# A change to a kernel

A Trainium2 kernel in raw Bass for eight cores. Each change is traced through the code before it is run; then its result is given, and at the end why.

## The inputs

From the reference program:

~~~python
kernel_name = 'mk_xattn_ffn_d2_seqx_r4_23f0f0'
~~~

The reference program's inputs, by name, type and shape, before any split over the cores:

~~~text
x: float32 [2, 1024, 256]
ctx_1024: float32 [2, 64, 256]
L0_xattn_Wq: float32 [256, 512]
L0_xattn_Wk: float32 [256, 512]
L0_xattn_Wv: float32 [256, 512]
L0_xattn_Wo: float32 [512, 256]
L0_xattn_bo: float32 [256]
L0_ffn_W1: float32 [8, 1024, 256]
L0_ffn_b1: float32 [8, 1024]
L0_ffn_W2: float32 [8, 256, 1024]
L0_ffn_b2: float32 [8, 256]
L1_xattn_Wq: float32 [256, 256]
L1_xattn_Wk: float32 [256, 256]
L1_xattn_Wv: float32 [256, 256]
L1_xattn_Wo: float32 [256, 256]
L1_ffn_gamma_x: float32 [256]
L1_ffn_gamma_slot: float32 [256]
L1_ffn_slot_embeds: float32 [8, 128, 256]
L1_ffn_w1: float32 [256, 1024]
L1_ffn_w2: float32 [1024, 256]
~~~

## The kernel

This version passes the check below. Parts that the changes do not touch are left out, as marked.

~~~python
import numpy as np
import concourse.bass as bass
from concourse import mybir
from contextlib import ExitStack
F32 = mybir.dt.float32
F32R = mybir.dt.float32r
ALU = mybir.AluOpType
ACT = mybir.ActivationFunctionType
AXX = mybir.AxisListType.X
CORES = 8
P = 128
BATCH, TOKENS, D = 2, 1024, 256
TILES = TOKENS // P
GROUPS = CORES // BATCH
GT = TOKENS // GROUPS
KT = D // P
KEYS = 64
H0, DH0 = 8, 64
# ... lines 19 to 24 stand in the diff
SLOTS = 1024
SM = SLOTS // P
CS = 2 * P
# ... lines 28 to 72 stand in the diff
PAIR_USERS = [(s[0][0], s[1]) for s in STEPS if s[0] == "T" or s[0] == "L" and s[1] != 3 or s[0] == "L_part" and s[2] == 0]
PAIR_OF = {u: ((n + 1) % 3) for n, u in enumerate(PAIR_USERS)}
PAIR_BEFORE = {u: PAIR_USERS[n - 3] if n >= 3 else None for n, u in enumerate(PAIR_USERS)}
PAIR_BANK = (2, 4, 6)
assert [PAIR_OF[u] for u in (("L", 0), ("L", 1), ("L", 2), ("L", 7), ("T", 6), ("T", 7))] == [1, 2, 0, 1, 2, 0]
PACK = {"ident": P, "ctx": KT * P, "pe": KT * KEYS, "mask_k": P, "mask_v": PC, "gx": KT, "gs": KT, "b1": GROUPS * OC}
def build(nc, x, packed, wq0T, wk0, wv0, wo0, bo, fw, fb2, wkv1T, wqo1T, slot, w1, w2, out):
    es = ExitStack()
    with es:
        base = 1152
        KB = 1024
        def place(name, cols, kb, dt=F32):
            return nc.alloc_sbuf_tensor_at(name, [P, cols], dt, offset=base + int(kb * KB))
        def sem(name):
            return es.enter_context(nc.semaphore(name))
# ... lines 88 to 101 left out
        vw_lo = place("vw_lo", GROUPS * D, 73, F32R)
        vw_f = place("vw_f", GROUPS * D, 73)
# ... lines 104 to 107 left out
        z0 = place("z0", GROUPS * D, 133)
        z = [place(f"z{i}", D, 199 + i) for i in range(2)]
        z_hi = [place(f"z_hi{i}", D, 201 + i, F32R) for i in range(2)]
        z_lo = [place(f"z_lo{i}", D, 203 + i, F32R) for i in range(2)]
        probs = place("probs", 2 * P, 209)
        pT_hi = place("pT_hi", 2 * P, 210, F32R)
        pT_lo = place("pT_lo", 2 * P, 211, F32R)
# ... lines 115 to 122 stand in the diff
        q_lo = [place(f"q_lo{i}", KT * GT, kb, F32R) for i, kb in enumerate((193, 173))]
        o_hi = place("o_hi", KT * GT, 195, F32R)
        o_lo = place("o_lo", KT * GT, 197, F32R)
        lnx, xT_hi, xT_lo = {}, {}, {}
        for ch, kb in zip("ABCD", (205, 207, 212, 205)):
            lnx[ch] = place(f"ln{ch}", 2 * D, kb)
        for ch, kb in zip("ABC", (175, 214, 218)):
            xT_hi[ch] = place(f"xT_hi{ch}", KT * GT, kb, F32R)
            xT_lo[ch] = place(f"xT_lo{ch}", KT * GT, kb + 2, F32R)
        wk0s = place("wk0s", KT * 512, 29)
        wv0s = place("wv0s", KT * 512, 33)
        wq0s = place("wq0s", 4 * D, 37)
        wo0s = place("wo0s", 4 * D, 41)
# ... lines 136 to 146 stand in the diff
        slot_s = place("slot_s", SM * D, 183)
        own_l = place("own_l", SM * GT, 214)
        top = place("top", GT, 163)
        diag = place("diag", GT, 164)
        part_sum = place("part_sum", 4 * GT, 166)
# ... lines 152 to 185 left out
        psum = es.enter_context(nc.psum_tensor("psum", [P, 8 * 512], F32))
        bank = [psum[:, i * 512:(i + 1) * 512] for i in range(8)]
        a_bank = (2, 3, 4, 6)
        vw_bank = (7, 6)
        y_bank = (bank[1], bank[3])
        def pair(u):
            b = 0 if u == ("L", 3) else PAIR_BANK[PAIR_OF[u]]
            return psum[:, b * 512:(b + 2) * 512]
        in_pack, in_k0, in_v0, in_q0, in_o0, in_bo, in_b2, in_kv1, in_qo, in_slot = (
# ... lines 195 to 207 stand in the diff
        xT_psum, xT_hid, xT_lod = sem("xT_psum"), sem("xT_hi_done"), sem("xT_lo_done")
        bn_done, st_ready, fl_done, ve_ready, rs_ready, ln_ready = {}, {}, sem("fl_done"), {}, {}, {}
        for ch in "ABCD":
            bn_done[ch] = sem(f"bn_done{ch}")
            st_ready[ch] = sem(f"st_ready{ch}")
            ve_ready[ch] = sem(f"ve_ready{ch}")
            rs_ready[ch] = sem(f"rs_ready{ch}")
            ln_ready[ch] = sem(f"ln_ready{ch}")
        x_ready = {"B": sem("x1_ready"), "C": sem("x2_ready"), "D": sem("x3_ready")}
        xn_hid, xn_lod = sem("xn_hi_done"), sem("xn_lo_done")
        (sc_psum, mx_done, e_in, e_out, sm_done, rc_done, p_ready, pT_psum, pT_hid, pT_lod, a_out, w_used, c_hid, c_lod, z_prod, z_step,
         z_hid, z_lod, b_out) = (sem(n) for n in (
             "sc_psum", "mx_done", "e_in", "e_out", "sm_done", "rc_done", "p_ready", "pT_psum", "pT_hi_done", "pT_lo_done", "a_out",
             "w_used", "c_hi_done", "c_lo_done", "z_prod", "z_step", "z_hi_done", "z_lo_done", "b_out"))
        (q_psum, q_hid, q_lod, s_psum, s_sig, o_part, o_hid, o_lod, c_out) = (sem(n) for n in (
             "q_psum", "q_hi_done", "q_lo_done", "s_psum", "s_sig", "o_part", "o_hi_done", "o_lo_done", "c_out"))
        (l_own, top_done, top_psum, top_neg, diag_done, spread_psum, own_shift, own_exp, sum_step, sum_psum) = (sem(n) for n in (
            "l_own", "top_done", "top_psum", "top_neg", "diag_done", "spread_psum", "own_shift", "own_exp", "sum_step", "sum_psum"))
        (l_psum, l_max, l_exp, l_rec, l_norm, t_psum, t_hid, t_lod, sl_psum, slT_hid, slT_lod) = (sem(n) for n in (
            "l_psum", "l_max", "l_exp", "l_rec", "l_norm", "t_psum", "t_hi_done", "t_lo_done",
            "sl_psum", "slT_hi_done", "slT_lo_done"))
        (h_psum, g_act, g_hi, g_lo, p_part, pr_hid, pr_lod, e2_hid, e2_lod, y_psum, y_rec, y_ready) = (sem(n) for n in (
# ... lines 230 to 233 left out
        def f(ap):
            return ap.bitcast(F32)
        def split3(outp, lhs, rhs, start, stop):
            nc.tensor.matmul(outp, lhs[0], rhs[1], start=start, stop=False, skip_group_check=True)
            nc.tensor.matmul(outp, lhs[1], rhs[0], start=False, stop=False, skip_group_check=True)
            return nc.tensor.matmul(outp, lhs[0], rhs[0], start=False, stop=stop, skip_group_check=True)
        def both(hi, lo, start, n):
            return hi[:, start:start + n], lo[:, start:start + n]
        def xT_dst(ch, g):
            tiles = (xTD_hi, xTD_lo) if ch == "D" else (xT_hi[ch], xT_lo[ch])
            s = slice(g * GT, (g + 1) * GT) if ch == "D" else slice(0, GT)
# ... lines 245 to 254 stand in the diff
            was = PAIR_BEFORE[u]
            if was is None:
                return
            if was[0] == "L":
                eng.wait_ge(l_own, was[1] + 1)
# ... lines 260 to 263 left out
        def _(sp):
            def load_w(g, k):
                part = slice(k * 4 * D, (k + 1) * 4 * D)
                if g >= 2:
                    sp.wait_ge(w_used, 4 * (g - 2) + k + 1)
                    sp.wait_ge(z_prod, 4 * (g - 2) + k + 1)
                sp.dma_start(w12r[g % 2][:, part], fw[g, k]).then_inc(in_w[g % 2][k], 16)
            def load_x(g):
                sp.dma_start(xg(g), x[g]).then_inc(in_x[g], 16)
            def load_pack():
                sp.dma_start(pack[:, :], packed).then_inc(in_pack, 16)
            def load_q0():
                sp.dma_start(wq0s[:, :], wq0T).then_inc(in_q0, 16)
            def load_b2():
                sp.wait_ge(consts, 3)
                sp.dma_start(z0[0:1, :], fb2).then_inc(in_b2, 16)
            def load_kv1():
                sp.dma_start(wkv1s[:, :], wkv1T).then_inc(in_kv1, 16)
            def load_qo():
# ... lines 283 to 315 stand in the diff
            sp.wait_ge(c_out, GROUPS)
            sp.dma_start(w1_f[:, :], w1).then_inc(in_ew1, 16)
            ov = out.rearrange("(t p) d -> t p d", p=P)
            for u in range(2):
                sp.wait_ge(y_ready, u + 1)
                sp.dma_start(ov[u, :, :], y[u][:, :]).then_inc(out_done, 16)
            sp.wait_ge(out_done, 32)
        @block.gpsimd
        def _(pool):
            g_ = nc.gpsimd
            g_.memset(ones[:, :], 1.0).then_inc(consts, 1)
            g_.memset(vB[:, :], 0.0).then_inc(consts, 1)
            g_.memset(z0[:, :], 0.0).then_inc(consts, 1)
            g_.memset(sc["mhalf"], -0.5).then_inc(consts, 1)
            pool.wait_ge(consts, 4)
            def bias(g, k):
# ... lines 332 to 339 left out
            def bias_sum(g, i):
                if i == 0:
                    pool.wait_ge(z_prod, 4 * g + 4)
                    g_.tensor_tensor(prod[:, 0:4 * D], prod[:, 0:4 * D], prod[:, 4 * D:8 * D], ALU.add).then_inc(z_step, 1)
# ... lines 344 to 353 left out
            def rstd(ch, g):
                if ch != "D":
                    pool.wait_ge(st_ready[ch], 2 * g + 2)
                    g_.tensor_scalar(sc["ve" + ch], sc["mv" + ch][:, 1:4:2], LN_EPS, None, ALU.add).then_inc(ve_ready[ch], 1)
                pool.wait_ge(ve_ready[ch], g + 1)
                g_.tensor_tensor(sc["rs" + ch], sc["ve" + ch], sc["mhalf"][:, 0:2], ALU.pow).then_inc(rs_ready[ch], 1)
            def zsplit(g):
                pool.wait_ge(z_hid, g + 1)
                g_.tensor_tensor(z_lo[g % 2][:, :], z[g % 2][:, :], f(z_hi[g % 2][:, :]), ALU.subtract).then_inc(z_lod, 1)
            def se_scale():
                pool.wait_ge(slot_sq, 2)
                g_.tensor_scalar(sc["ss"], sc["ss"], NORM_EPS ** 2, None, ALU.max).then_inc(slot_rs, 1)
                pool.wait_ge(slot_rs, 1)
                g_.tensor_tensor(sc["rss"], sc["ss"], sc["mhalf"], ALU.pow).then_inc(slot_rs, 1)
                pool.wait_ge(slot_rs, 2)
                g_.tensor_scalar(sc["rss"], sc["rss"], float(D) ** 0.5, None, ALU.mult).then_inc(slot_rs, 1)
                pool.wait_ge(slot_rs, 3)
                for i in range(2):
                    rows = slot_s[:, i * (4 * D):(i + 1) * (4 * D)].rearrange("p (m n) -> p m n", m=4)
                    g_.tensor_tensor(rows, rows, sc["rss"][:, 4 * i:4 * i + 4].unsqueeze(2).to_broadcast([P, 4, D]), ALU.mult).then_inc(slot_ready, 1)
            def normed(ch, g):
                pool.wait_ge(xn_hid, g + 1)
                part = slice(g * 2 * D, (g + 1) * 2 * D)
                g_.tensor_tensor(xn_lo[:, part], lnx["D"][:, :], f(xn_hi[:, part]), ALU.subtract).then_inc(xn_lod, 1)
            def heads_v():
                pool.wait_ge(vw_hid, 1)
                g_.tensor_tensor(vw_lo[:, :], vw_f[:, :], f(vw_hi[:, :]), ALU.subtract).then_inc(vw_lod, 1)
            def wqo():
                pool.wait_ge(wqo_hid, 1)
                g_.tensor_tensor(wqo_lo[:, :], wqo_f[:, :], f(wqo_hi[:, :]), ALU.subtract).then_inc(wqo_lod, 1)
# ... lines 384 to 393 stand in the diff
                pool.wait_ge(sum_step, 1)
# ... lines 395 to 401 stand in the diff
        @block.scalar
        def _(act):
            a_ = nc.scalar
            for dst, src, there in ((wk0s, wk0, in_k0), (wv0s, wv0, in_v0), (wo0s, wo0, in_o0)):
                act.dma_start(dst[:, :], src).then_inc(there, 16)
            act.dma_start(bo_s[:, :], bo.to_broadcast([P, D])).then_inc(in_bo, 16)
            def copy(dst, src, done):
                a_.activation(dst, src, ACT.Copy).then_inc(done, 1)
            xT_used = {"A": sc_psum, "B": b_out, "C": q_psum}
            def xT(ch, g):
# ... lines 412 to 415 left out
            def keys():
# ... lines 417 to 420 left out
            def heads_k():
# ... lines 422 to 426 left out
            def heads_v():
                act.wait_ge(vwf_done, 2)
                copy(vw_hi[:, :], vw_f[:, :], vw_hid)
            def softmax(g):
                act.wait_ge(e_in, g + 1)
                a_.activation(probs[:, :], probs[:, :], ACT.Exp, scale=DH0 ** -0.5).then_inc(e_out, 1)
            def probsT(g):
# ... lines 434 to 437 left out
            def l1_keys():
                act.wait_ge(kc_made, 1)
                copy(kc_hi[:, :], kc_f[:, :], kc_hid)
            def wqo():
                act.wait_ge(in_qo, 16)
                copy(wqo_hi[:, :], wqo_f[:, :], wqo_hid)
            def csplit(g):
# ... lines 445 to 447 left out
                copy(c_hi[g % 2][:, :], bank[5], c_hid)
            def zsplit(g):
# ... lines 450 to 452 left out
                copy(z_hi[g % 2][:, :], z[g % 2][:, :], z_hid)
            def squares(i):
                act.wait_ge(in_slot, 16)
                for m in range(4 * i, 4 * i + 4):
                    last = a_.activation(sq[:, m * D:(m + 1) * D], slot_s[:, m * D:(m + 1) * D], ACT.Square, accum_out=sc["ss"][:, m:m + 1])
                last.then_inc(slot_sq, 1)
            def se(q):
# ... lines 460 to 483 stand in the diff
            def normed(ch, g):
                act.wait_ge(ln_ready["D"], 2 * g + 2)
                copy(xn_hi[:, g * 2 * D:(g + 1) * 2 * D], lnx["D"][:, :], xn_hid)
            def logits(m):
                act.wait_ge(l_max, m + 1)
                if m >= 3:
                    act.wait_ge(t_psum, m - 2)
                a_.activation(ef[m % 3][:, :], pair(("L", m)), ACT.Exp, bias=sc["ncol"][:, m:m + 1],
                              accum_out=sc["zcol"][:, m:m + 1]).then_inc(l_exp, 1)
                copy(own_l[:, m * GT:(m + 1) * GT], pair(("L", m))[:, 0:GT], l_own)
                act.wait_ge(l_rec, m + 1)
                a_.activation(ef[m % 3][:, :], ef[m % 3][:, :], ACT.Copy, scale=sc["rcol"][:, m:m + 1]).then_inc(l_norm, 1)
            def weights_T(m):
# ... lines 497 to 504 left out
            def w1_(i):
                act.wait_ge(in_ew1, 16)
                a_.activation(quarters(w1_hi, i), quarters(w1_f, i), ACT.Copy, scale=packs["gx"][:, i // 2:i // 2 + 1]).then_inc(w1_hid, 1)
            def w2_(i):
                act.wait_ge(in_ew2, 16)
                copy(quarters(w2_hi, i), quarters(w2_f, i), w2_hid)
            def hidden(c, j):
# ... lines 512 to 515 left out
                a_.activation(hf[j % 2][:, :], bank[4 + j % 2], ACT.Gelu).then_inc(g_act, 1)
            def expert(c, j):
                if j == 3:
                    act.wait_ge(p_part, 4 * c + 4)
                    copy(quarters(pr_hi, c), bank[0], pr_hid)
            def spread(i):
                act.wait_ge(own_shift, i + 1)
                half = own_l[:, i * 4 * GT:(i + 1) * 4 * GT]
                a_.activation(half, half, ACT.Exp).then_inc(own_exp, 1)
            def own_split(i):
                act.wait_ge(own_exp, i + 1)
                half = slice(i * 4 * GT, (i + 1) * 4 * GT)
# ... lines 528 to 534 stand in the diff
                    steps[name](*which)
                if (name, *which) == ("softmax", GROUPS - 1):
                    a_.activation(sc["warm"][:, 0:1], ones[:, 0:1], ACT.Sigmoid).then_inc(warmed, 1)
                if (name, *which) == ("S_out", 2):
                    a_.activation(sc["warm"][:, 1:2], ones[:, 0:1], ACT.Gelu).then_inc(warmed, 1)
        @block.vector
        def _(dve):
            v_ = nc.vector
            def low(dst, src, hi, done):
                v_.tensor_tensor(dst, src, f(hi), ALU.subtract).then_inc(done, 1)
            def stats(ch, g):
                if ch == "A":
# ... lines 547 to 551 left out
                for u in range(2):
                    v_.bn_stats(sc["bn" + ch][:, 6 * u:6 * u + 6], xs[:, (2 * g + u) * D:(2 * g + u + 1) * D]).then_inc(bn_done[ch], 1)
            def aggr(ch, g):
# ... lines 555 to 557 left out
                for u in range(2):
                    v_.bn_aggr(sc["mv" + ch][:, 2 * u:2 * u + 2], sc["bn" + ch][:, 6 * u:6 * u + 6]).then_inc(st_ready[ch], 1)
# ... lines 560 to 566 left out
            def normed(ch, g):
# ... lines 568 to 576 left out
            def xT(ch, g):
# ... lines 578 to 582 left out
            def keys():
# ... lines 584 to 586 left out
            def values():
                dve.wait_ge(consts, 2)
                dve.wait_ge(v0_psum, 1)
                for par in range(2):
                    rows = slice(DH0 * par, DH0 * (par + 1))
                    v_.tensor_copy(vB[rows, :].rearrange("p (n r j) -> p n r j", r=2, j=WK)[:, :, par, :],
                                   bank[1][rows, 0:4 * KEYS].rearrange("p (n j) -> p n j", j=WK)).then_inc(vB_done, 1)
            def heads_k():
# ... lines 595 to 602 left out
            def heads_v():
# ... lines 604 to 611 left out
            def scores_max(g):
# ... lines 613 to 616 left out
            def scores(g):
# ... lines 618 to 621 left out
            def softmax_sum(g):
# ... lines 623 to 626 left out
            def softmax_rec(g):
# ... lines 628 to 631 left out
            def softmax(g):
                dve.wait_ge(rc_done, g + 1)
                v_.tensor_tensor(pv, pv, wide(sc["rc"]), ALU.mult).then_inc(p_ready, 1)
            def probsT(g):
                dve.wait_ge(pT_hid, g + 1)
                low(pT_lo[:, :], bank[3][:, 0:2 * P], pT_hi[:, :], pT_lod)
            def attend(g):
                dve.wait_ge(a_out, g + 1)
                residual("B", g, 6)
            def l1_keys():
                dve.wait_ge(l1_psum, 1)
                v_.tensor_tensor(kc_f[:, :].rearrange("p (c h s) -> p c h s", c=KT, h=2),
                                 bank[7][:, 0:KT * KEYS].rearrange("p (c s) -> p c s", c=KT).unsqueeze(2).to_broadcast([P, KT, 2, KEYS]),
                                 packs["mask_k"].rearrange("p (h s) -> p h s", h=2).unsqueeze(1).to_broadcast([P, KT, 2, KEYS]),
                                 ALU.mult).then_inc(kc_made, 1)
                dve.wait_ge(kc_hid, 1)
                low(kc_lo[:, :], kc_f[:, :], kc_hi[:, :], kc_lod)
            def l1_values():
                dve.wait_ge(l1_psum, 2)
                v_.tensor_tensor(vc[:, :].rearrange("p (m n) -> p m n", n=PC), bank[7][:, 0:D].rearrange("p (m n) -> p m n", n=PC),
                                 packs["mask_v"].unsqueeze(1).to_broadcast([P, PAIRS, PC]), ALU.mult).then_inc(vc_made, 1)
            def csplit(g):
                dve.wait_ge(c_hid, g + 1)
                low(c_lo[g % 2][:, :], bank[5], c_hi[g % 2][:, :], c_lod)
            def ffn(g):
                dve.wait_ge(b_out, g + 1)
                residual("C", g, 4)
            def se_scale():
                v_.tensor_tensor(sc["gg"], packs["gx"], packs["gs"], ALU.mult).then_inc(gg_ready, 1)
            def se(q):
# ... lines 662 to 671 stand in the diff
            def val(g, ct):
                dve.wait_ge(o_hid, g + 1)
                low(o_lo[:, :], bank[3], o_hi[:, :], o_lod)
            def proj(g):
                dve.wait_ge(c_out, g + 1)
                residual("D", g, 3)
            def logits(m):
                dve.wait_ge(l_psum, m + 1)
                v_.tensor_reduce(sc["ncol"][:, m:m + 1], pair(("L", m)), AXX, ALU.max, negate=True).then_inc(l_max, 1)
                dve.wait_ge(l_exp, m + 1)
                v_.reciprocal(sc["rcol"][:, m:m + 1], sc["zcol"][:, m:m + 1]).then_inc(l_rec, 1)
            def weights_T(m):
# ... lines 684 to 693 left out
            def hidden(c, j):
# ... lines 695 to 701 left out
            def expert(c, j):
# ... lines 703 to 705 left out
            def own_top():
                dve.wait_ge(l_own, SM)
                v_.tensor_reduce(top[:, :], own_l[:, :].rearrange("p (m n) -> p n m", m=SM), AXX, ALU.max).then_inc(top_done, 1)
            def own_topT():
                dve.wait_ge(top_psum, 1)
                v_.tensor_reduce(sc["nrow"], bank[6][:, 0:GT].rearrange("p (u n) -> p u n", u=2), AXX, ALU.max, negate=True).then_inc(top_neg, 1)
                dve.wait_ge(top_neg, 1)
                for u in range(2):
                    v_.tensor_scalar(diag[:, u * P:(u + 1) * P], ident, sc["nrow"][:, u:u + 1], None, ALU.mult).then_inc(diag_done, 1)
            def spread(i):
                dve.wait_ge(spread_psum, 1)
                half = own_l[:, i * 4 * GT:(i + 1) * 4 * GT].rearrange("p (m n) -> p m n", m=4)
                v_.tensor_tensor(half, half, bank[7][:, 0:GT].unsqueeze(1).to_broadcast([P, 4, GT]), ALU.add).then_inc(own_shift, 1)
            def own_split(i):
                dve.wait_ge(e2_hid, i + 1)
                half = slice(i * 4 * GT, (i + 1) * 4 * GT)
                low(e2T_lo[:, half], own_l[:, half], e2T_hi[:, half], e2_lod)
            def own_sumT():
                dve.wait_ge(sum_psum, 1)
                v_.reciprocal(sc["rrow"], bank[6][:, 0:2]).then_inc(y_rec, 1)
            def finish():
                dve.wait_ge(y_rec, 1)
                for u in range(2):
                    dve.wait_ge(y_psum, u + 1)
                    v_.scalar_tensor_tensor(out=y[u][:, :], in0=y_bank[u][:, 0:D], scalar=sc["rrow"][:, u:u + 1],
# ... lines 731 to 737 stand in the diff
                if name in steps:
                    steps[name](*which)
        @block.tensor
        def _(pe_):
            mm = nc.tensor.matmul
            def xT(ch, g):
# ... lines 744 to 747 left out
                elif n == 1:
# ... lines 749 to 765 left out
            def warm():
# ... lines 767 to 769 left out
            def keys():
# ... lines 771 to 773 left out
            def values():
                pe_.wait_ge(in_v0, 16)
                project_ctx(1, wv0s, v0_psum)
            def heads_k():
                pe_.wait_ge(in_q0, 16)
                pe_.wait_ge(kT0_done, 1)
                for k in range(KT):
                    for h in range(H0):
                        par, i = h % 2, h // 2
                        rows = slice(DH0 * par, DH0 * (par + 1))
# ... lines 784 to 786 left out
            def heads_v():
                pe_.wait_ge(vB_done, 2)
                pe_.wait_ge(in_o0, 16)
                for g in range(GROUPS):
                    if g == 2:
                        pe_.wait_ge(a_lod, 4)
                    for ct in range(4):
                        rows, b = slice(PC * ct, PC * (ct + 1)), (ct * GROUPS + g) * 2 * WK
# ... lines 795 to 798 left out
            def l1_keys():
                pe_.wait_ge(in_kv1, 16)
                pe_.wait_ge(vwf_done, 1)
                for ct in range(KT):
                    for k in range(KT):
                        last = mm(bank[7][:, ct * KEYS:(ct + 1) * KEYS], wkv1s[:, 2 * k * D + ct * P:2 * k * D + (ct + 1) * P], ctx_s[:, k * P:k * P + KEYS],
                                  start=k == 0, stop=k == KT - 1, skip_group_check=True)
                last.then_inc(l1_psum, 1)
            def l1_values():
                pe_.wait_ge(kc_made, 1)
                for k in range(KT):
                    last = mm(bank[7][:, 0:D], ctx_s[:, k * P:(k + 1) * P], wkv1s[:, (2 * k + 1) * D:(2 * k + 2) * D], start=k == 0, stop=k == KT - 1,
                              skip_group_check=True)
                last.then_inc(l1_psum, 1)
            def se(q):
# ... lines 814 to 823 left out
            def scores(g):
# ... lines 825 to 834 left out
            def probsT(g):
# ... lines 836 to 841 left out
            def attend(g):
# ... lines 843 to 850 left out
            def fuse(g, k):
# ... lines 852 to 854 left out
                for c in (2 * k, 2 * k + 1):
                    w1c, w2c = (4 * k + c % 2) * D, (4 * k + 2 + c % 2) * D
                    for m in range(KT):
                        last = mm(bank[5][:, m * D:(m + 1) * D], w12r[g % 2][:, w1c + m * P:w1c + (m + 1) * P],
                                  w12r[g % 2][:, w2c:w2c + D], start=c == 0 and m == 0, stop=c == OC - 1 and m == KT - 1,
                                  skip_group_check=True)
                last.then_inc(w_used, 1)
            def ffn(g):
                pe_.wait_ge(c_lod, g + 1)
                pe_.wait_ge(z_lod, g + 1)
                pe_.wait_ge(xT_lod, XT_TURN["B", g] + 1)
                if g == 0:
                    pe_.wait_ge(ones_done, 1)
                else:
                    pe_.wait_ge(x_ready["C"], g)
                for u in range(2):
                    o = bank[4][:, u * D:(u + 1) * D]
                    for k in range(KT):
                        split3(o, tokens("B", k, u), both(c_hi[g % 2], c_lo[g % 2], k * D, D), k == 0, False)
                    mm(o, ones_r[:, :], z_lo[g % 2][:, :], start=False, stop=False, skip_group_check=True)
                    last = mm(o, ones_r[:, :], z_hi[g % 2][:, :], start=False, stop=True, skip_group_check=True)
                last.then_inc(b_out, 1)
            def query(g):
                pe_.wait_ge(xT_lod, XT_TURN["C", g] + 1)
                if g == 0:
                    pe_.wait_ge(wqo_lod, 1)
                    pe_.wait_ge(e_in, GROUPS)
                else:
                    pe_.wait_ge(q_lod, g)
                for ct in range(KT):
                    for k in range(KT):
                        last = split3(bank[2][:, ct * GT:(ct + 1) * GT], both(wqo_hi, wqo_lo, 2 * k * D + ct * P, P),
# ... lines 887 to 916 stand in the diff
                        pe_.wait_ge(pT_lod, GROUPS)
                    else:
                        pe_.wait_ge(x_ready["D"], g)
# ... lines 920 to 926 stand in the diff
                for u in range(2):
                    for ct in range(KT):
                        last = split3(bank[3][:, u * D:(u + 1) * D], both(o_hi, o_lo, ct * GT + u * P, P),
                                      both(wqo_hi, wqo_lo, (2 * ct + 1) * D, D), ct == 0, ct == KT - 1)
                last.then_inc(c_out, 1)
            def logits(m, start, n):
                for k in range(KT):
                    last = split3(pair(("L", m))[:, start:start + n], both(se_hi, se_lo, k * SLOTS + m * P, P),
                                  both(xTD_hi, xTD_lo, k * TOKENS + start, n), k == 0, k == KT - 1)
                return last
            def L_part(m, g):
# ... lines 938 to 940 left out
                if (m, g) == (0, 0):
                    pe_.wait_ge(x_ready["C"], GROUPS)
                elif (m, g) == (0, 2):
                    pe_.wait_ge(c_lod, GROUPS)
                elif (m, g) in ((1, 0), (1, 2)):
                    pe_.wait_ge(s_sig, 4 * GROUPS - (g == 0))
                elif (m, g) == (2, 0):
                    pe_.wait_ge(q_lod, GROUPS)
                elif (m, g) == (2, 2):
                    pe_.wait_ge(x_ready["D"], GROUPS)
# ... lines 951 to 953 left out
            def L(m):
# ... lines 955 to 960 left out
            def weights_T(m):
# ... lines 962 to 964 left out
                    last = nc.tensor.transpose(pair(("T", m))[:, t * P:(t + 1) * P], ef[m % 3][:, t * P:(t + 1) * P], ident)
# ... lines 966 to 978 left out
            def hidden(c, j):
# ... lines 980 to 992 left out
            def expert(c, j):
# ... lines 994 to 1004 left out
            def own_topT():
# ... lines 1006 to 1010 left out
            def spread():
                pe_.wait_ge(diag_done, 2)
                mm(bank[7][:, 0:GT], ones[:, :], diag[:, :], start=True, stop=True, skip_group_check=True).then_inc(spread_psum, 1)
            def own_sumT():
# ... lines 1015 to 1018 left out
            def combine(c):
# ... lines 1020 to 1030 left out
            steps = {"warm": warm, "keys": keys, "values": values, "heads_k": heads_k, "heads_v": heads_v, "xT": xT, "l1_keys": l1_keys, "l1_values": l1_values, "se": se, "scores": scores, "probsT": probsT, "attend": attend,
# ... lines 1032 to 1043 left out
def kernel(**inputs):
# ... lines 1045 to 1066 left out
    for core in range(CORES):
# ... lines 1068 to 1087 left out
    outp = nc.dram_tensor("out_0", (GT, D), F32, kind="ExternalOutput").ap()
# ... lines 1089 to 1092 left out
~~~

## The check

Each version is built for the chip and then run in the instruction-level simulator with its race detector on. The run must end, and the outputs must be finite and agree with the reference within bounds. A version can fail by a data race, a semaphore race, a deadlock, NaN or inf, wrong values, a read of memory that it has not written, or a refusal by the build. The simulator fills memory that was never written with NaN and refuses most reads of bytes that still belong to an earlier tile.

## Change 1, to the kernel above

~~~diff
--- before.py
+++ after.py
@@ -19,6 +19,7 @@
 WK = KEYS // GROUPS
 H1, DH1 = 16, 16
 PAIRS = H1 // 2
+PAIR_STEP = ((0, 1), (4, 5), (2, 3), (6, 7))
 PC = 2 * DH1
 INTER = 1024
 OC = INTER // P
@@ -28,45 +29,43 @@
 CHUNKS = SLOTS // CS
 LN_EPS, NORM_EPS = 1e-5, 1e-12
 WARM_UP = 12
-STACKED = 2
 WPARTS = 4
 ORDER = """
-warm stats.A.0 rstd.A.0 ld_x.0 ld_pack ld_q0 rstd.A.1 aggr.A.0 normed.A.0 keys_out keys xT_out.A.0 ld_x.1 stats.A.1 xT.A.0
-heads_k bias.0.0 rstd.A.2 bias.0.1 aggr.A.1 heads_k_out ld_w.0.0 ld_x.2 values ld_w.0.1 values_out heads_v_lo ld_x.3 ld_w.0.2
-scores.0 fuse.0.0 bias.0.2 scores_max.0 bias.0.3 scores_out.0 softmax.0 heads_v stats.A.2 bias_sum.0.0 normed.A.1 ld_w.0.3
-aggr.A.2 softmax_sum.0 softmax_rec.0 heads_v_out softmax_out.0 xT.A.1 normed.A.2 xT.A.2 xT_out.A.1 scores.1 bias_sum.0.1
-probsT.0 scores_max.1 scores_out.1 attend.0 ld_slot probsT_out.0 fuse.0.1 ld_b2 scores.2 softmax_sum.1 attend_out.0 stats.B.0
-softmax_rec.1 rstd.A.3 ld_kv1 ld_w.1.2 softmax.1 ld_w.1.0 xT_out.A.2 stats.A.3 aggr.B.0 aggr.A.3 squares.0 softmax_out.1
-probsT.1 fuse.0.2 xT.A.3 zsplit.0 scores_max.2 ld_w.1.1 scores_out.2 rstd.B.0 softmax_sum.2 ld_qo attend.1 ld_w.2.1 se_scale
-bias.1.0 softmax_rec.2 probsT_out.1 normed.A.3 ld_w.1.3 normed.B.0 attend_out.1 xT.B.0 fuse.0.3 scores.3 softmax.2 squares.1
-ld_w.2.2 ld_w.2.3 l1_keys xT_out.A.3 bias.1.1 ffn.0 probsT.2 l1_values softmax_out.2 fuse.1.0 fuse.1.1 se.0 ld_w.2.0
-scores_max.3 xT_out.B.0 csplit.0 l1_keys_out fuse.1.2 ffn_out.0 stats.C.0 bias.1.2 softmax.3 attend.2 fuse.1.3 aggr.C.0 se.1
-scores_out.3 l1_values_out stats.B.1 rstd.C.0 xT.B.1 rstd.B.1 bias.1.3 fuse.2.0 bias_sum.1.0 xT.C.0 fuse.2.1 fuse.2.2
-aggr.B.1 normed.C.0 fuse.2.3 ld_w.3.3 se_out.0 probsT_out.2 bias_sum.1.1 normed.B.1 csplit.1 bias.2.0 probsT.3 ffn.1
-softmax_sum.3 ld_w.3.0 bias.2.1 se.2 attend.3 fuse.3.0 attend_out.2 query.0 xT_out.B.1 fuse.3.1 xT.B.2 softmax_rec.3 fuse.3.2
-stats.B.2 softmax_out.3 aggr.B.2 wqo xT.C.1 zsplit.1 bias.2.2 se.3 ffn.2 rstd.B.2 probsT_out.3 se_out.1 bias.2.3 csplit.2
-ffn_out.1 attend_out.3 wqo_lo query.1 bias_sum.2.0 xT_out.C.0 rstd.C.1 ld_w.3.1 bias_sum.2.1 stats.C.1 ld_w.3.2 aggr.C.1
-normed.B.2 stats.B.3 sig.0.0 se_out.2 sig.0.1 aggr.B.3 xT_out.B.2 query_out.0 zsplit.2 fuse.3.3 bias.3.0 normed.C.1
-xT_out.C.1 sig.0.2 sig.0.3 val.0.0 se_out.3 bias.3.1 val.0.1 ffn_out.2 stats.C.2 aggr.C.2 query_out.1 bias.3.2 xT.B.3
-normed.C.2 xT.C.2 sig_out.0.0 rstd.B.3 sig.1.0 sig_out.0.1 sig_out.0.2 sig.1.1 normed.B.3 proj.0 csplit.3 val.1.0 query.2
-sig_out.0.3 sig.1.2 ffn.3 val_out.0.1 sig.1.3 xT_out.B.3 rstd.C.2 xT_out.C.2 proj_out.0 sig_out.1.0 stats.D.0 bias.3.3
-sig_out.1.1 spread_keys bias_sum.3.0 sig.2.0 bias_sum.3.1 zsplit.3 query_out.2 rstd.D.0 rstd.C.3 aggr.D.0 val.1.1 ffn_out.3
-sig_out.1.2 sig.2.1 sig.2.2 sig.2.3 xT.C.3 proj.1 query.3 sig_out.1.3 sig_out.2.0 stats.C.3 aggr.C.3 val.2.0 val_out.1.1
-normed.C.3 xT.D.0 normed.D.0 sig_out.2.1 val.2.1 sig_out.2.2 xT_out.C.3 sig.3.0 proj_out.1 sig.3.1 sig.3.2 stats.D.1
-normed_out.D.0 aggr.D.1 proj.2 sig_out.2.3 query_out.3 xT_out.D.0 val_out.2.1 normed.D.1 sig.3.3 val.3.0 val.3.1 xT.D.1
-sig_out.3.0 L_part.0.0 proj_out.2 proj.3 sig_out.3.1 stats.D.2 L_part.1.0 rstd.D.1 L_part.0.1 sig_out.3.2 L_part.2.0
-normed_out.D.1 xT.D.2 w2.0 sig_out.3.3 aggr.D.2 val_out.3.1 rstd.D.2 normed.D.2 xT_out.D.1 L_part.1.1 xT.D.3 L_part.0.2
-L_part.0.3 w2.1 proj_out.3 normed_out.D.2 rstd.D.3 stats.D.3 L_part.1.2 aggr.D.3 normed.D.3 L_part.2.1 L_part.2.2 L_part.1.3
-L_part.2.3 xT_out.D.2 xT_out.D.3 L_out.0 T.0 L_out.1 L_out.2 L.3 T_out.0 T.1 L.4 T_out.1 w2.2 normed_out.D.3 L_out.3 L_out.4
-L.5 L_out.5 T_out.2 T.2 T_out.3 S.0 T.3 w2.3 S_out.0 L_out.6 L.6 w1.0 T_out.4 T.4 T.5 S.1 L.7 S.2 T_out.5 hidden.0.0 w1.1
-hidden.0.1 T.6 hidden.0.2 w1.2 w1.3 hidden.0.3 L_out.7 own_top T.7 hidden.1.0 expert.0.0 hidden.1.1 own_topT expert.0.1
-expert.0.2 spread hidden.1.2 hidden_out.0.0 hidden_out.0.1 S_out.1 hidden_out.0.2 hidden.1.3 expert.0.3 S_out.2
-hidden_out.0.3 T_out.6 hidden.2.0 hidden_out.1.0 S.3 expert.1.0 expert.1.1 own_sumT own_topT_out combine.0 T_out.7
-hidden_out.1.1 hidden_out.1.2 expert.1.2 hidden.2.1 spread_out.0 hidden.2.2 spread_out.1 expert.1.3 expert_out.0.3
-own_split.0 hidden.2.3 S_out.3 hidden.3.0 own_split.1 hidden_out.1.3 hidden_out.2.0 hidden_out.2.1 expert_out.1.3
-hidden_out.2.2 expert.2.0 expert.2.1 expert.2.2 hidden_out.2.3 hidden_out.3.0 hidden_out.3.1 expert_out.2.3 combine.1
-hidden.3.1 hidden_out.3.2 expert.2.3 hidden.3.2 hidden_out.3.3 expert_out.3.3 own_sumT_out finish hidden.3.3 expert.3.0
-expert.3.1 expert.3.2 expert.3.3 own_sum combine.2 combine.3
+ld_pack ld_q0 ld_x.0 ld_w.0.0 ld_x.1 ld_w.0.1 ld_w.0.2 ld_w.0.3 ld_x.2 ld_x.3 ld_b2 ld_kv1 ld_w.1.0 ld_w.1.1 ld_w.1.2 ld_w.1.3
+ld_qo ld_slot warm keys keys_out stats.A.0 aggr.A.0 rstd.A.0 values normed.A.0 fuse.0.0 ld_w.2.0 heads_k values_out stats.A.1
+aggr.A.1 heads_k_out bias.0.0 fuse.0.1 ld_w.2.1 xT.A.0 xT_out.A.0 rstd.A.1 heads_v normed.A.1 scores.0 heads_v_out
+scores_max.0 bias.0.1 fuse.0.2 ld_w.2.2 bias.0.2 scores_out.0 bias.0.3 bias_sum.0.0 bias_sum.0.1 stats.A.2 xT.A.1 fuse.0.3
+ld_w.2.3 aggr.A.2 stats.A.3 softmax.0 softmax_sum.0 xT_out.A.1 softmax_rec.0 heads_v_lo rstd.A.2 zsplit.0 l1_keys
+softmax_out.0 probsT.0 csplit.0 scores.1 probsT_out.0 wqo attend.0 fuse.1.0 ld_w.3.0 normed.A.2 scores_max.1 scores_out.1
+fuse.1.1 ld_w.3.1 attend_out.0 softmax.1 xT.A.2 aggr.A.3 bias.1.0 bias.1.1 bias.1.2 bias.1.3 stats.B.0 aggr.B.0 squares.0
+softmax_sum.1 l1_keys_out softmax_rec.1 softmax_out.1 xT_out.A.2 fuse.1.2 ld_w.3.2 squares.1 probsT.1 scores.2 rstd.A.3
+rstd.B.0 normed.B.0 probsT_out.1 xT.B.0 scores_max.2 scores_out.2 softmax.2 normed.A.3 softmax_sum.2 attend.1 fuse.1.3
+ld_w.3.3 xT_out.B.0 attend_out.1 stats.B.1 wqo_lo se_scale xT.A.3 softmax_rec.2 xT_out.A.3 ffn.0 aggr.B.1 bias_sum.1.0
+rstd.B.1 l1_values ffn_out.0 scores.3 csplit.1 softmax_out.2 stats.C.0 probsT.2 l1_values_out probsT_out.2 fuse.2.0
+scores_max.3 se.0 aggr.C.0 scores_out.3 softmax.3 normed.B.1 attend.2 rstd.C.0 normed.C.0 softmax_sum.3 xT.C.0 softmax_rec.3
+attend_out.2 xT_out.C.0 softmax_out.3 se_out.0 bias_sum.1.1 bias.2.0 xT.B.1 query.0 probsT.3 zsplit.1 xT_out.B.1 se.1 bias.2.1
+se_out.1 stats.B.2 bias.2.2 ffn.1 ffn_out.1 se.2 query_out.0 bias.2.3 bias_sum.2.0 stats.C.1 probsT_out.3 fuse.2.1 fuse.2.2
+aggr.C.1 rstd.C.1 aggr.B.2 rstd.B.2 fuse.2.3 se_out.2 normed.C.1 xT.C.1 normed.B.2 bias_sum.2.1 attend.3 xT_out.C.1 se.3
+attend_out.3 xT.B.2 query.1 csplit.2 se_out.3 bias.3.0 xT_out.B.2 sig.0.0 fuse.3.0 stats.B.3 zsplit.2 ffn.2 sig_out.0.0
+query_out.1 ffn_out.2 aggr.B.3 stats.C.2 aggr.C.2 bias.3.1 sig.0.1 bias.3.2 bias.3.3 fuse.3.1 sig_out.0.1 sig.0.2 sig_out.0.2
+fuse.3.2 sig.0.3 sig_out.0.3 val.0.0 rstd.C.2 normed.C.2 rstd.B.3 xT.C.2 sig.1.0 normed.B.3 xT_out.C.2 val.0.1 bias_sum.3.0
+fuse.3.3 xT.B.3 sig_out.1.0 val_out.0.1 xT_out.B.3 proj.0 proj_out.0 sig.1.1 csplit.3 bias_sum.3.1 query.2 stats.D.0 zsplit.3
+sig_out.1.1 sig.1.2 ffn.3 sig_out.1.2 sig.1.3 aggr.D.0 query_out.2 val.1.0 sig_out.1.3 sig.2.0 rstd.D.0 ffn_out.3 sig_out.2.0
+sig.2.1 stats.C.3 aggr.C.3 rstd.C.3 normed.D.0 val.1.1 normed.C.3 sig_out.2.1 normed_out.D.0 val_out.1.1 sig.2.2 sig_out.2.2
+sig.2.3 sig_out.2.3 xT.C.3 xT.D.0 xT_out.C.3 proj.1 query.3 proj_out.1 val.2.0 w2.0 xT_out.D.0 stats.D.1 w2.1 query_out.3
+aggr.D.1 val.2.1 val_out.2.1 rstd.D.1 w2.2 normed.D.1 sig.3.0 sig_out.3.0 sig.3.1 normed_out.D.1 sig_out.3.1 proj.2 sig.3.2
+sig_out.3.2 sig.3.3 proj_out.2 sig_out.3.3 stats.D.2 aggr.D.2 rstd.D.2 val.3.0 val.3.1 xT.D.1 val_out.3.1 xT_out.D.1
+normed.D.2 normed_out.D.2 proj.3 xT.D.2 L_part.0.0 proj_out.3 stats.D.3 L_part.1.0 aggr.D.3 L_part.0.1 rstd.D.3 xT_out.D.2
+L_part.2.0 normed.D.3 normed_out.D.3 xT.D.3 L_part.1.1 xT_out.D.3 L_part.0.2 L_part.0.3 L_part.1.2 L_part.2.1 L_part.2.2
+L_part.1.3 L_out.0 L_part.2.3 T.0 L_out.1 L_out.2 L.3 T_out.0 T.1 T_out.1 L_out.3 L.4 L_out.4 L.5 T.2 L_out.5 S.0 T_out.2 T.3
+T_out.3 w1.0 w1.1 S_out.0 L.6 T.4 L_out.6 T_out.4 w1.2 w1.3 S.1 T.5 T_out.5 L.7 S_out.1 L_out.7 T.6 own_top T_out.6 S.2
+hidden.0.0 hidden_out.0.0 own_topT T.7 T_out.7 hidden.0.1 hidden_out.0.1 hidden.0.2 hidden_out.0.2 hidden.0.3 own_topT_out
+S_out.2 S.3 spread w2.3 expert.0.0 expert.0.1 hidden_out.0.3 hidden.1.0 spread_out.0 spread_out.1 hidden_out.1.0 hidden.1.1
+expert.0.2 expert.0.3 hidden_out.1.1 expert_out.0.3 own_sum hidden.1.2 hidden_out.1.2 hidden.1.3 hidden_out.1.3 expert.1.0
+expert.1.1 expert.1.2 expert.1.3 hidden.2.0 expert_out.1.3 S_out.3 hidden_out.2.0 hidden.2.1 hidden_out.2.1 hidden.2.2
+hidden_out.2.2 hidden.2.3 own_split.0 hidden_out.2.3 expert.2.0 expert.2.1 hidden.3.0 hidden_out.3.0 expert.2.2 expert.2.3
+own_split.1 hidden.3.1 hidden_out.3.1 own_sumT expert_out.2.3 hidden.3.2 hidden_out.3.2 hidden.3.3 expert.3.0 own_sumT_out
+expert.3.1 expert.3.2 hidden_out.3.3 expert.3.3 combine.0 expert_out.3.3 combine.1 combine.2 combine.3 finish
 """
 STEPS = [tuple(int(part) if part.isdigit() else part for part in word.split(".")) for word in ORDER.split()]
 XT_TURN = {s[1:]: n for n, s in enumerate(s for s in STEPS if s[0] == "xT")}
@@ -115,8 +114,6 @@
         wqo_hi = place("wqo_hi", 2 * KT * D, 109, F32R)
         wqo_lo = place("wqo_lo", 2 * KT * D, 113, F32R)
         wqo_f = place("wqo_f", 2 * KT * D, 113)
-        kw = place("kw", PAIRS * P, 141, F32R)
-        q_stack = [place(f"q_stack{i}", PAIRS * GT, 145 + 8 * i, F32R) for i in range(2)]
         vc = place("vc", PAIRS * PC, 161)
         sig = [place(f"sig{i}", 2 * GT, 163 + 2 * i) for i in range(4)]
         q_hi = [place(f"q_hi{i}", KT * GT, kb, F32R) for i, kb in enumerate((191, 171))]
@@ -136,11 +133,9 @@
         wkv1s = place("wkv1s", KT * 2 * D, 45)
         kT0 = place("kT0", 4 * KEYS, 49)
         vB = place("vB", 2 * 4 * KEYS, 50)
-        kc_hi = place("kc_hi", KT * P, 137, F32R)
-        kc_lo = place("kc_lo", KT * P, 138, F32R)
-        kc_f = place("kc_f", KT * P, 138)
-        kz_hi = place("kz_hi", PAIRS * P, 179, F32R)
-        kz_lo = place("kz_lo", PAIRS * P, 175, F32R)
+        kc_hi = place("kc_hi", KT * P, 141, F32R)
+        kc_lo = place("kc_lo", KT * P, 142, F32R)
+        kc_f = place("kc_f", KT * P, 142)
         hcT = place("hcT", KT * KEYS, 139)
         bo_s = place("bo_s", D, 140)
         sq = place("sq", SM * D, 153)
@@ -195,13 +190,12 @@
             sem(n) for n in ("in_pack", "in_k0", "in_v0", "in_q0", "in_o0", "in_bo", "in_b2", "in_kv1", "in_qo", "in_slot"))
         in_x = [sem(f"in_x{i}") for i in range(GROUPS)]
         in_w = [[sem(f"in_w{i}_{k}") for k in range(WPARTS)] for i in range(2)]
-        q_in = [[sem(f"q_in{i}_{k}") for k in range(2)] for i in range(2)]
-        kw_in, in_ew1, in_ew2, out_done = (sem(n) for n in ("kw_in", "in_ew1", "in_ew2", "out_done"))
+        in_ew1, in_ew2, out_done = (sem(n) for n in ("in_ew1", "in_ew2", "out_done"))
         (consts, ones_done, hc_ready, k0_psum, v0_psum, kT0_done, vB_done, bo_done, a_psum, a_hid, a_lod, vw_psum, vwf_done,
-         vw_hid, vw_lod, l1_psum, kc_made, kc_hid, kc_lod, kz_zero, kz_done, vc_made, wqo_hid, wqo_lod) = (sem(n) for n in (
+         vw_hid, vw_lod, l1_psum, kc_made, kc_hid, kc_lod, vc_made, wqo_hid, wqo_lod) = (sem(n) for n in (
              "consts", "ones_done", "hc_ready", "k0_psum", "v0_psum", "kT0_done", "vB_done", "bo_done", "a_psum", "a_hi_done",
              "a_lo_done", "vw_psum", "vwf_done", "vw_hi_done", "vw_lo_done", "l1_psum", "kc_made", "kc_hi_done",
-             "kc_lo_done", "kz_zero", "kz_done", "vc_made", "wqo_hi_done", "wqo_lo_done"))
+             "kc_lo_done", "vc_made", "wqo_hi_done", "wqo_lo_done"))
         slot_sq, slot_rs, slot_ready, gg_ready, se_psum, se_hid, se_lod = (sem(n) for n in (
             "slot_sq", "slot_rs", "slot_ready", "gg_ready", "se_psum", "se_hi_done", "se_lo_done"))
         w1_hid, w1_lod, w2_hid, w2_lod, warmed = (sem(n) for n in ("w1_hi_done", "w1_lo_done", "w2_hi_done", "w2_lo_done", "warmed"))
@@ -245,10 +239,6 @@
             return [t[:, :].rearrange("p (k n) -> p k n", k=KT)[:, :, s] for t in tiles]
         def xT_bank(ch, g):
             return bank[XT_TURN[ch, g] % 2]
-        def kc_rows(t, i):
-            return t[PC * i:PC * (i + 1), :].rearrange("p (c n) -> p c n", c=KT)
-        def kz_rows(t, i):
-            return t[PC * i:PC * (i + 1), :].rearrange("p (c i n) -> p c i n", c=KT, i=4)[:, :, i, :]
         def quarters(t, q):
             return t[:, q * 512:(q + 1) * 512]
         def wait_pair(eng, u):
@@ -283,33 +273,12 @@
                 sp.dma_start(wqo_f[:, :], wqo1T).then_inc(in_qo, 16)
             def load_slot():
                 sp.dma_start(slot_s[:, :], slot).then_inc(in_slot, 16)
-            def l1_keys():
-                sp.wait_ge(kc_hid, 1)
-                sp.wait_ge(kc_lod, 1)
-                for i in range(4):
-                    for s, src in enumerate((kc_hi, kc_hi, kc_lo)):
-                        sp.dma_start(f(kw[PC * s:PC * (s + 1), :]).rearrange("p (c i n) -> p c i n", c=KT, i=4)[:, :, i, :],
-                                     f(src[PC * i:PC * (i + 1), :]).rearrange("p (c n) -> p c n", c=KT)).then_inc(kw_in, 16)
-            def query(g):
-                if g >= STACKED:
-                    return
-                sp.wait_ge(q_lod, g + 1)
-                if g == 1:
-                    sp.wait_ge(slot_sq, 2)
-                if g >= 2:
-                    sp.wait_ge(s_psum, 4 * (g - 1))
-                for i in range(4):
-                    for s, src in enumerate((q_lo[g % 2], q_hi[g % 2], q_hi[g % 2])):
-                        sp.dma_start(f(q_stack[g % 2][PC * s:PC * (s + 1), :]).rearrange("p (c i n) -> p c i n", c=KT, i=4)[:, :, i, :],
-                                     f(src[PC * i:PC * (i + 1), :]).rearrange("p (c n) -> p c n", c=KT)).then_inc(q_in[g % 2][i // 2], 16)
-            steps = {"ld_pack": load_pack, "ld_q0": load_q0, "ld_x": load_x, "ld_w": load_w, "ld_b2": load_b2, "ld_kv1": load_kv1, "ld_qo": load_qo, "ld_slot": load_slot,
-                     "l1_keys_out": l1_keys, "query_out": query}
+            steps = {"ld_pack": load_pack, "ld_q0": load_q0, "ld_x": load_x, "ld_w": load_w, "ld_b2": load_b2, "ld_kv1": load_kv1, "ld_qo": load_qo, "ld_slot": load_slot}
             for name, *which in STEPS:
                 if name in steps:
                     steps[name](*which)
             sp.wait_ge(se_lod, 4)
-            sp.wait_ge(kz_done, 8)
-            sp.wait_ge(kw_in, 12 * 16)
+            sp.wait_ge(l1_psum, 2)
             sp.wait_ge(z_step, 4 * GROUPS)
             sp.wait_ge(b_out, GROUPS)
             sp.dma_start(w2_f[:, :], w2).then_inc(in_ew2, 16)
@@ -384,10 +353,6 @@
             def w2_(i):
                 pool.wait_ge(w2_hid, i + 1)
                 g_.tensor_tensor(quarters(w2_lo, i), quarters(w2_f, i), f(quarters(w2_hi, i)), ALU.subtract).then_inc(w2_lod, 1)
-            def spread_keys():
-                pool.wait_ge(sc_psum, GROUPS)
-                for t in (kz_hi, kz_lo):
-                    g_.memset(f(t[:, :]), 0.0).then_inc(kz_zero, 1)
             def own_sum():
                 pool.wait_ge(own_exp, 2)
                 g_.tensor_tensor(part_sum[:, :], own_l[:, 0:4 * GT], own_l[:, 4 * GT:8 * GT], ALU.add).then_inc(sum_step, 1)
@@ -395,7 +360,7 @@
                 g_.tensor_tensor(part_sum[:, 0:2 * GT], part_sum[:, 0:2 * GT], part_sum[:, 2 * GT:4 * GT], ALU.add).then_inc(sum_step, 1)
                 pool.wait_ge(sum_step, 2)
                 g_.tensor_tensor(part_sum[:, 0:GT], part_sum[:, 0:GT], part_sum[:, GT:2 * GT], ALU.add).then_inc(sum_step, 1)
-            steps = {"heads_v_lo": heads_v, "wqo_lo": wqo, "spread_keys": spread_keys, "own_sum": own_sum, "bias": bias, "bias_sum": bias_sum, "rstd": rstd, "zsplit": zsplit, "se_scale": se_scale, "normed_out": normed, "w2": w2_}
+            steps = {"heads_v_lo": heads_v, "wqo_lo": wqo, "own_sum": own_sum, "bias": bias, "bias_sum": bias_sum, "rstd": rstd, "zsplit": zsplit, "se_scale": se_scale, "normed_out": normed, "w2": w2_}
             for name, *which in STEPS:
                 if name in steps:
                     steps[name](*which)
@@ -460,24 +425,18 @@
                 act.wait_ge(gg_ready, 1)
                 act.wait_ge(se_psum, q + 1)
                 a_.activation(quarters(se_hi, q), bank[7], ACT.Copy, scale=sc["gg"][:, q // 2:q // 2 + 1]).then_inc(se_hid, 1)
-            def spread_keys():
-                act.wait_ge(kz_zero, 2)
-                for i in range(4):
-                    copy(kz_rows(kz_hi, i), kc_rows(kc_hi, i), kz_done)
             def query(g):
                 act.wait_ge(q_psum, g + 1)
-                if g >= 2 + STACKED:
+                if g >= 2:
                     act.wait_ge(s_psum, 4 * (g - 1))
-                elif g >= 2:
-                    for half in range(2):
-                        act.wait_ge(q_in[g % 2][half], 6 * 16 * (g // 2))
                 copy(q_hi[g % 2][:, :], bank[2], q_hid)
             def sig_(g, j):
                 n = 4 * g + j
                 act.wait_ge(s_psum, n + 1)
                 if g >= 1:
-                    act.wait_ge(o_part, 2 * g - 1 + j // 2)
-                a_.activation(sig[j][:, :], bank[6 + j % 2], ACT.Sigmoid, scale=DH1 ** -0.5).then_inc(s_sig, 1)
+                    act.wait_ge(o_part, 2 * g - 1 + j % 2)
+                a_.activation(sig[j][:, :].rearrange("p (i n) -> p i n", i=2),
+                              psum[:, 6 * 512:8 * 512].rearrange("p (i h n) -> p h i n", i=2, h=2)[:, j % 2], ACT.Sigmoid, scale=DH1 ** -0.5).then_inc(s_sig, 1)
             def val(g, ct):
                 act.wait_ge(o_part, 2 * g + 2)
                 copy(o_hi[:, :], bank[3], o_hid)
@@ -528,7 +487,7 @@
                 copy(e2T_hi[:, half], own_l[:, half], e2_hid)
             steps = {"keys_out": keys, "heads_k_out": heads_k, "heads_v_out": heads_v, "squares": squares,
                      "xT_out": xT, "softmax": softmax, "probsT_out": probsT, "l1_keys_out": l1_keys, "wqo": wqo, "csplit": csplit, "zsplit": zsplit,
-                     "se_out": se, "spread_keys": spread_keys, "query_out": query, "sig_out": sig_, "val_out": val, "normed_out": normed, "L_out": logits,
+                     "se_out": se, "query_out": query, "sig_out": sig_, "val_out": val, "normed_out": normed, "L_out": logits,
                      "T_out": weights_T, "S_out": slots, "w1": w1_, "w2": w2_, "hidden_out": hidden, "expert_out": expert, "spread_out": spread, "own_split": own_split}
             for name, *which in STEPS:
                 if name in steps:
@@ -662,10 +621,6 @@
                 dve.wait_ge(se_hid, q + 1)
                 v_.scalar_tensor_tensor(out=quarters(se_lo, q), in0=bank[7], scalar=sc["gg"][:, q // 2:q // 2 + 1],
                                         in1=f(quarters(se_hi, q)), op0=ALU.mult, op1=ALU.subtract).then_inc(se_lod, 1)
-            def spread_keys():
-                dve.wait_ge(kz_zero, 2)
-                for i in range(4):
-                    v_.tensor_copy(kz_rows(kz_lo, i), kc_rows(kc_lo, i)).then_inc(kz_done, 1)
             def query(g):
                 dve.wait_ge(q_hid, g + 1)
                 low(q_lo[g % 2][:, :], bank[2], q_hi[g % 2][:, :], q_lod)
@@ -731,7 +686,7 @@
                                             in1=xs[:, u * D:(u + 1) * D], op0=ALU.mult, op1=ALU.add).then_inc(y_ready, 1)
             steps = {"keys": keys, "values_out": values, "heads_k_out": heads_k, "heads_v_out": heads_v, "stats": stats, "aggr": aggr, "normed": normed, "xT_out": xT, "scores_max": scores_max, "scores_out": scores, "softmax_sum": softmax_sum, "softmax_rec": softmax_rec, "softmax_out": softmax, "probsT_out": probsT, "attend_out": attend,
                      "l1_keys_out": l1_keys, "l1_values_out": l1_values, "csplit": csplit, "ffn_out": ffn, "se_scale": se_scale, "se_out": se,
-                     "spread_keys": spread_keys, "query_out": query, "val_out": val, "proj_out": proj, "L_out": logits, "T_out": weights_T,
+                     "query_out": query, "val_out": val, "proj_out": proj, "L_out": logits, "T_out": weights_T,
                      "S_out": slots, "w1": w1_, "hidden_out": hidden, "expert_out": expert, "own_top": own_top, "own_topT_out": own_topT, "spread_out": spread, "own_split": own_split,
                      "own_sumT_out": own_sumT, "finish": finish}
             for name, *which in STEPS:
@@ -887,30 +842,24 @@
                                       tokens("C", k), k == 0, k == KT - 1)
                 last.then_inc(q_psum, 1)
             def sig_(g, j):
-                n = 4 * g + j
-                if g >= STACKED:
-                    pe_.wait_ge(q_lod, g + 1)
-                    pe_.wait_ge(kz_done, 8)
-                elif j < 2:
-                    pe_.wait_ge(q_in[g % 2][j], 6 * 16 * (g // 2 + 1))
-                if n == 0:
-                    pe_.wait_ge(kw_in, 12 * 16)
+                turn = 4 * g + j
+                pe_.wait_ge(q_lod, g + 1)
+                if turn == 0:
+                    pe_.wait_ge(kc_lod, 1)
                     pe_.wait_ge(x_ready["B"], GROUPS)
-                elif n == 1:
                     pe_.wait_ge(se_lod, 4)
-                else:
-                    pe_.wait_ge(s_sig, n - 1)
-                for i in range(2):
-                    m = 2 * j + i
-                    if g >= STACKED:
-                        last = split3(bank[6 + j % 2][:, i * GT:(i + 1) * GT], both(kz_hi, kz_lo, m * P, P),
-                                      both(q_hi[g % 2], q_lo[g % 2], m // 4 * GT, GT), True, True)
-                        continue
-                    last = mm(bank[6 + j % 2][:, i * GT:(i + 1) * GT], kw[0:3 * PC, m * P:(m + 1) * P],
-                              q_stack[g % 2][0:3 * PC, m * GT:(m + 1) * GT], start=True, stop=True, skip_group_check=True)
+                elif turn >= 2:
+                    pe_.wait_ge(s_sig, turn - 1)
+                if turn >= 1 and j % 2 == 0:
+                    pe_.wait_ge(s_psum, turn)
+                for n, (keys, q) in enumerate(((kc_hi, q_lo), (kc_lo, q_hi), (kc_hi, q_hi))):
+                    for i, m in enumerate(PAIR_STEP[j]):
+                        rows = slice(PC * (m % 4), PC * (m % 4 + 1))
+                        last = mm(bank[6 + i][:, j % 2 * GT:(j % 2 + 1) * GT], keys[rows, m // 4 * P:(m // 4 + 1) * P],
+                                  q[g % 2][rows, m // 4 * GT:(m // 4 + 1) * GT], start=n == 0, stop=n == 2, skip_group_check=True)
                 last.then_inc(s_psum, 1)
             def val(g, ct):
-                pe_.wait_ge(s_sig, 4 * g + 2 * ct + 2)
+                pe_.wait_ge(s_sig, 4 * g + 3 + ct)
                 if ct == 0:
                     if g == 0:
                         pe_.wait_ge(vc_made, 1)
@@ -920,7 +869,7 @@
                 for i in range(4):
                     m = 4 * ct + i
                     last = mm(bank[3][PC * i:PC * (i + 1), ct * GT:(ct + 1) * GT], vc[:, m * PC:(m + 1) * PC],
-                              sig[m // 2][:, m % 2 * GT:(m % 2 + 1) * GT], start=True, stop=True, skip_group_check=True)
+                              sig[ct + i // 2 * 2][:, m % 2 * GT:(m % 2 + 1) * GT], start=True, stop=True, skip_group_check=True)
                 last.then_inc(o_part, 1)
             def proj(g):
                 pe_.wait_ge(o_lod, g + 1)
~~~

### Trace

1. Hunks, in order.
   - `PAIR_STEP` is added; `STACKED` goes; `ORDER` is rewritten for every engine.
   - `kw`, `q_stack`, `kz_hi` and `kz_lo` go. `kc_hi` moves from 137 to 141, and `kc_lo`/`kc_f` from 138 to 142.
   - Semaphores `q_in`, `kw_in`, `kz_zero` and `kz_done` go, as do the `kc_rows` and `kz_rows` helpers.
   - SP loses its stacking DMAs. The `w2_f` load now waits `l1_psum` 2 in place of `kz_done` and `kw_in`.
   - `spread_keys` goes on Pool, ACT and DVE.
   - For g >= 2, ACT `query` always waits `s_psum`. ACT `sig_` reads halves of banks 6 and 7 together, with a new `o_part` index.
   - PE `sig_` is rewritten with 32-row operands. `val` gets a new `s_sig` value and a new `sig` index.

2. Space. `kc_hi` has 256 fp32 columns, so 1 KiB: 141 to 142. `kc_lo` shares 142 to 143 with `kc_f`, as it shared 138 before. Old `kw` held 141 to 145, and `bo_s` ends at 141. `w2_f`'s address and other late tenants of 141 to 143 are in omitted lines, so that aliasing cannot be settled here.

3. Are the new operands written before they are read? ACT writes `kc_hi` after `kc_made`. DVE writes `kc_lo` after `kc_hid`, incrementing `kc_lod`. PE turn 0 has `pe_.wait_ge(kc_lod, 1)`, covering both. Every turn has `pe_.wait_ge(q_lod, g + 1)`; `q_lod` follows `q_hid`, so both halves of q are present.

4. Is q overwritten early? For g=2, ACT `query` waits `s_psum` 4, meaning all four turns of g=0 are complete; for g=3 it waits 8. DVE follows through `q_hid`. The stacked DMA readers are gone, so their waits have no remaining purpose.

5. Operand shapes. `PC` is 32, and rows `PC*(m%4)` start at 0, 32, 64 or 96 for both operands. The output covers 128 partitions and 256 columns inside one bank. The Trainium skill's TensorE page allows row tiles at these starts.

6. Can two row tiles write one bank at once?
   - j=0 uses m=0 (rows 0) in bank 6 and m=1 (rows 32) in bank 7; j=1 uses m=4,5, the same row tiles and banks.
   - j=2 uses m=2,3 (rows 64 and 96), and j=3 uses m=6,7 (rows 64 and 96).
   - The tile in a bank changes entering j=2 and entering the next j=0. There `if turn >= 1 and j % 2 == 0: pe_.wait_ge(s_psum, turn)` demands every earlier turn. Turn 2 waits 2, turn 4 waits 4, turn 14 waits 14. Row tiles do not meet.

7. Accumulation. Each bank gets `start` at n=0 and additions at n=1,2 into the same columns. The start clears bits for the other half's columns too, but that group has ended and its data stays. The three products hi·lo, lo·hi and hi·hi are right.

8. Values through `sig`. ACT views the banks as `(i h n)` and takes h=j%2, giving pair i of `PAIR_STEP[j]`. For ct=0, `val` reads `sig[0]` for m=0,1 and `sig[2]` for m=2,3; for ct=1, `sig[1]` for 4,5 and `sig[3]` for 6,7. These match. `val` waits 4g+3 for ct=0 (turns j=0..2) and 4g+4 for ct=1. Rewriting `sig[j]` waits `o_part` 2g-1+j%2: even j needs val(g-1,0), odd j needs val(g-1,1). Correct.

9. Same-byte reuse in PSUM. Turn t writes half j%2, last read by activation t-2. `s_sig >= turn - 1` means activations 0..t-2 are done, so the bytes themselves are safe.

10. What about the whole bank? Previously turn n wrote bank `6 + j % 2` while activation n-1 read the other bank. Now every turn writes both banks and every activation reads both. Take turn 9 (`sig.2.1`).
    - Its PE waits are `q_lod` 3 and `s_sig` 8; j=1 gives no `s_psum` wait.
    - Activation 8 waits `s_psum` 9, set by turn 8, and `o_part` 3, set by `val.1.0`. It reads columns 0:256 of banks 6 and 7 on all partitions and makes `s_sig` 9.
    - Turn 9 writes columns 256:512 of the same banks.
    - On PE, `ORDER` puts nothing between `sig.2.0` and `sig.2.1`.
    
    So nothing orders activation 8 with turn 9.

11. Does another wait close it? `val.1.1` comes after `sig.2.1`, and `q_lod` 3 was met before turn 8. For even turns, `s_psum` orders PE with PE only: turn 10 waits `s_sig` 9, leaving activation 9 free to read both banks while turn 10 writes them. The Trainium skill's PSUM page treats a TensorE write beside a ScalarE read in one bank and quadrant as a collision even at disjoint columns, with wrong read data. The pattern is open from turn 1, which has no `s_sig` wait at all; intervening PE work may hide it there, but adjacent turns such as 8 and 9 are exposed.

12. A related place: `L_part(1,0)` waits only `s_sig` 15, while activation 15 now reads bank 6 as well. On PE, `val.3.1` comes earlier and waits `s_sig` 16, so this closes through queue order.

13. Deadlock. `sig_out.1.0` needs `o_part` 1, and `val.0.0` is listed before it. `sig_out.2.1` needs 4, and `val.1.1` precedes it. `query.0` needs `e_in` 4, and `scores_out.3` precedes it. `w2.0` needs `b_out` 4 and `z_step` 16, and `ffn.3` and `bias_sum.3.1` precede it. `w1.0` needs `c_out` 4, after `proj.3`. No cycle appears on printed lines.

14. Weighing. Arithmetic, SBUF reuse and step order hold where printed. The fault found is an unordered PE write and ACT read in banks 6 and 7. The bytes are disjoint, so a detector working by bytes alone would let it through; the check counts a PSUM bank conflict as a data race. The forecast is a data race by bank conflict, first likely where neighbouring sig turns run back to back.

Verdict before the run: it fails with a data race (chance of passing: 39 in 100).

### Result

The version failed with a data race.

~~~text
PsumBankConflict: PSUM bank conflict (core 0): PE WRITE(psum) and the earlier Activation READ(psum) both use PSUM bank 6, partitions 0-31, and nothing orders them: the earlier instruction is Activation instruction #51 and engine PE is only synchronized with Activation instructions through #50.
Prior Instruction I-512 : ACT Activation wait:S[s_psum]>=1 out=[dt.float32@sig0_86_set:[[512, 128], [1, 512]]] in=[dt.float32@psum_set+3072:[[4096, 128], [512, 2], [1, 256]], 0, 0.25, 0] func=ActivationFunctionType.Sigmoid  update:S[s_sig]++1
Current Instruction I-1727 :  PE Matmult wait:S[q_lo_done]>=1 out=[dt.float32@psum_set+3328:[[4096, 128], [1, 256]]] in=[dt.float32r@q_lo0_92_set+256:[[512, 32], [1, 256]], dt.float32r@kc_hi_113_set+128:[[256, 32], [1, 128]]] start_tensor_calc=True stop_tensor_calc=False tile_size=(32, 128) tile_position=(0, 0) 
~~~

## Trying a fix

Steps 10 and 11 found it. The message shows turn 1: `sig.0.1` starts m=4 at column 3328 of `psum`, bank 6, waiting `q_lo_done` 1; Activation #51 is `sig_out.0.0`, reading from 3072. `elif turn >= 2` skips turn 1 and `turn - 1` lags elsewhere. Each turn needs `s_sig` at `turn`.

~~~diff
--- before.py
+++ after.py
@@ -849,6 +849,6 @@
                     pe_.wait_ge(x_ready["B"], GROUPS)
                     pe_.wait_ge(se_lod, 4)
-                elif turn >= 2:
-                    pe_.wait_ge(s_sig, turn - 1)
+                else:
+                    pe_.wait_ge(s_sig, turn)
                 if turn >= 1 and j % 2 == 0:
                     pe_.wait_ge(s_psum, turn)
~~~

Activation n-1 must finish before PE turn n writes either bank, so both unordered cases close. A deadlock is the new risk: the wait makes turn n depend on the preceding `sig_out`. In `ORDER` every such `sig_out` stands before the next `sig`, and the `val` behind its `o_part` count stands earlier too. The 32-row operands and the two-bank layout stay. Aliasing in left-out lines, especially under `w2_f`, could still show a second fault. Chance of passing: 85 in 100.

The patched version passed the check.

The run confirms that waiting for `s_sig` at `turn` closes the reported conflict and brings no deadlock; the patched version was not run on a chip. It cures the fault: every activation reads both banks, so the order is needed. It gives up the overlap of a turn with the activation before it. The even-turn `s_psum` wait is now implied and could go. `L_part.1.0` still asks for 15, covered by `val.3.1` at 16.

## Why change 1 failed

The rule is that a TensorE write and a ScalarE read of one bank and quadrant must be ordered even at different columns. It comes from the Trainium skill's PSUM page and the message. Before the change turn n wrote `bank[6 + j % 2]` while activation n-1 read the other bank, so a wait for `s_sig` n-1, and none at n=1, was enough.

On a chip an overlap returns wrong data and raises `PSUM_COLLISION`, by the same page. Turn 9 follows turn 8 directly on PE while activation 8 reads, so harm is likely; not run.

The trace in hindsight. Steps 10 and 11 decided it: both banks written and read, with `s_sig` one activation short, "open from turn 1".

False: step 14, "first likely where neighbouring sig turns run back to back". The report is at turn 1, with `fuse.3.0` and `ffn.2` between. Step 11's "intervening PE work may hide it there" was a guess about timing and orders nothing; the message shows PE synchronized with Activation only through #50, so the work between did not close the conflict.

The recounted 8, 9, 3 and 15 in steps 10 to 12 hold. Steps 2 and 13 rested partly on left-out lines; the patched version passed with the placements at 141 and 142 and with the `ORDER` of the change, so neither hid a second fault that the check reports.

To carry over. When a change makes an engine's PSUM read or the matmuls of one turn span more banks than before, recount each cross-engine wait per bank and quadrant rather than per column, starting with the first turns that have no wait at all.
